# A change to a kernel

A Trainium2 kernel in Tile. Each change is traced through the code before it is run; then its result is given, and at the end why.

## The kernel

This version passes the check below.

~~~python
from contextlib import ExitStack
import concourse.bass as bass
import concourse.tile as tile
from concourse import mybir
from concourse.masks import make_identity
from concourse._compat import with_exitstack
F32 = mybir.dt.float32
AF = mybir.ActivationFunctionType
ALU = mybir.AluOpType
AX = mybir.AxisListType
PSUM = bass.MemoryType.PSUM
DRAM = bass.MemoryType.DRAM
P = 128
E = 256
KC = E // P
HD = 16
W = 64
TB = 512
NT = TB // P
NEG = -1.0e30
LOW = -3.0e38
EPS = 1e-5
@with_exitstack
def adaln_block_kernel(
    ctx: ExitStack,
    tc: tile.TileContext,
    x: bass.AP,
    w_qkv_t: bass.AP,
    w_out_t: bass.AP,
    w_router_t: bass.AP,
    extra_scale: bass.AP,
    extra_bias: bass.AP,
    w_gate_t: bass.AP,
    w_up_t: bass.AP,
    w_down_t: bass.AP,
    c: bass.AP,
    w_mod: bass.AP,
    out: bass.AP,
):
    nc = tc.nc
    S = x.shape[0]
    NB = S // TB
    NE = extra_scale.shape[1]
    NF = w_gate_t.shape[1]
    TOPK = 4
    DI = 176
    NR = NE * DI
    NJ = -(-NF // P)
    const = ctx.enter_context(tc.tile_pool(name="const", bufs=1))
    keep = ctx.enter_context(tc.tile_pool(name="keep", bufs=1))
    dram = ctx.enter_context(tc.tile_pool(name="dram", bufs=1, space=DRAM))
    xs = []
    for b in range(NB):
        xs.append(keep.tile([P, NT, E], F32, tag=f"x{b}", name=f"x{b}"))
    x_v = x.rearrange("(b t p) d -> b p t d", p=P, t=NT)
    out_v = out.rearrange("(b t p) d -> b p t d", p=P, t=NT)
    c_sb = const.tile([P, KC], F32, name="c_sb")
    wqkv = const.tile([P, KC, 3 * E], F32, name="wqkv")
    wo = const.tile([P, KC, E], F32, name="wo")
    wr = const.tile([P, KC, 2 * NE], F32, name="wr")
    scale_b = const.tile([P, NE], F32, name="scale_b")
    bias_b = const.tile([P, NE], F32, name="bias_b")
    wg = const.tile([P, KC, NF], F32, name="wg")
    wu = const.tile([P, KC, NF], F32, name="wu")
    wd = const.tile([P, NJ, E], F32, name="wd")
    def rows(w):
        return w.rearrange("(k p) n -> p k n", p=P)
    ident = const.tile([P, P], F32, name="ident")
    make_identity(nc, ident)
    eps_b = const.tile([P, 1], F32, name="eps_b")
    nc.vector.memset(eps_b, EPS)
    parity = const.tile([P, 2], F32, name="parity")
    by_parity = ident[:, :].rearrange("p (a t d) -> p t a d", t=2, d=HD)
    for par in range(2):
        nc.vector.tensor_reduce(parity[:, par : par + 1], by_parity[:, par], AX.XY, ALU.add)
    nc.vector.tensor_scalar(parity, parity, HD**-0.5, None, ALU.mult)
    mask = const.tile([P, 4, 2 * W], F32, name="mask")
    mask0 = const.tile([P, 4, 2 * W], F32, name="mask0")
    nc.gpsimd.memset(mask[0:W], 0.0)
    nc.gpsimd.affine_select(
        out=mask[0:W], in_=mask[0:W], compare_op=ALU.is_ge, fill=NEG, base=0,
        pattern=[[0, 4], [1, 2 * W]], channel_multiplier=-1,
    )
    nc.gpsimd.affine_select(
        out=mask[0:W], in_=mask[0:W], compare_op=ALU.is_ge, fill=NEG, base=W,
        pattern=[[0, 4], [-1, 2 * W]], channel_multiplier=1,
    )
    nc.vector.tensor_copy(mask[W:P], mask[0:W])
    nc.vector.tensor_copy(mask0, mask)
    nc.vector.memset(mask0[:, 0, 0:W], NEG)
    mod = const.tile([P, 6, KC], F32, name="mod")
    h2 = [keep.tile([P, KC, TB], F32, tag=f"h2_{b}", name=f"h2_{b}") for b in range(NB)]
    coef = [dram.tile([NE, TB], F32, tag=f"coef{b}", name=f"coef{b}") for b in range(NB)]
    def sigmoid(pool, shape, src, tag):
        t = pool.tile(shape, F32, tag=tag, name=tag)
        nc.scalar.activation(t, src, AF.Exp, scale=-1.0)
        nc.vector.tensor_scalar(t, t, 1.0, None, ALU.add)
        nc.vector.reciprocal(t, t)
        return t
    def norm_t(pool, psum, xb, half, dst):
        mv = pool.tile([P, NT, 2], F32, tag="mv", name="mv")
        rstd = pool.tile([P, NT], F32, tag="rstd", name="rstd")
        for t in range(NT):
            st = pool.tile([P, 6], F32, tag="st", name="st")
            nc.vector.bn_stats(st, xb[:, t, :])
            nc.vector.bn_aggr(mv[:, t, :], st)
        nc.scalar.activation(rstd, mv[:, :, 1], AF.Sqrt, bias=eps_b[:, 0:1])
        nc.vector.reciprocal(rstd, rstd)
        xn = pool.tile([P, NT, E], F32, tag="xn", name="xn", bufs=1)
        for t in range(NT):
            nc.vector.tensor_scalar(
                xn[:, t, :], xb[:, t, :], mv[:, t, 0:1], rstd[:, t : t + 1],
                ALU.subtract, ALU.mult,
            )
        for k in range(KC):
            ps = psum.tile([P, NT, P], F32, tag="mm", name="ps_xt")
            for t in range(NT):
                nc.tensor.transpose(ps[:, t, :], xn[:, t, k * P : (k + 1) * P], ident)
            nc.scalar.activation(
                dst[:, k, :], ps[:, :, :].rearrange("p t q -> p (t q)"), AF.Identity,
                bias=mod[:, 3 * half, k : k + 1], scale=mod[:, 3 * half + 1, k : k + 1],
            )
    def add_gated(pool, psum, ps_y, half, xb, dst):
        ys = pool.tile([P, KC, TB], F32, tag="ys", name="ys", bufs=1)
        for k in range(KC):
            nc.vector.tensor_scalar(
                ys[:, k, :], ps_y[k], mod[:, 3 * half + 2, k : k + 1], None, ALU.mult
            )
        for t2 in range(NT // 2):
            ps = psum.tile([P, 2, E], F32, tag="mm", name="ps_y")
            for t in range(2):
                for k in range(KC):
                    nc.tensor.transpose(
                        ps[:, t, k * P : (k + 1) * P],
                        ys[:, k, (2 * t2 + t) * P : (2 * t2 + t + 1) * P],
                        ident,
                    )
            at = slice(2 * t2, 2 * t2 + 2)
            nc.vector.tensor_tensor(dst[:, at, :], ps, xb[:, at, :], ALU.add)
    with tc.tile_pool(name="wm", bufs=1) as wm, tc.tile_pool(
        name="ps_w", bufs=1, space=PSUM
    ) as ps_w:
        wmod = wm.tile([P, KC, 6 * E], F32, name="wmod")
        nc.sync.dma_start(out=c_sb, in_=c)
        nc.sync.dma_start(out=xs[0], in_=x_v[0])
        nc.sync.dma_start(out=wmod, in_=rows(w_mod))
        nc.sync.dma_start(out=wqkv, in_=rows(w_qkv_t))
        for b in range(1, NB):
            nc.sync.dma_start(out=xs[b], in_=x_v[b])
        nc.sync.dma_start(out=wo, in_=rows(w_out_t))
        nc.sync.dma_start(out=wr, in_=rows(w_router_t))
        nc.sync.dma_start(out=scale_b, in_=extra_scale.to_broadcast([P, NE]))
        nc.sync.dma_start(out=bias_b, in_=extra_bias.to_broadcast([P, NE]))
        nc.sync.dma_start(out=wg, in_=rows(w_gate_t))
        nc.sync.dma_start(out=wu, in_=rows(w_up_t))
        full = NF // P
        nc.sync.dma_start(
            out=wd[:, 0:full, :], in_=w_down_t[0 : full * P].rearrange("(j p) n -> p j n", p=P)
        )
        if NF % P:
            nc.sync.dma_start(out=wd[0 : NF % P, full, :], in_=w_down_t[full * P : NF])
        sc = sigmoid(wm, [P, KC], c_sb, "sc")
        nc.vector.tensor_tensor(sc, sc, c_sb, ALU.mult)
        ps = ps_w.tile([P, 6, KC], F32, tag="mm", name="ps_mod")
        for v in range(6):
            for m in range(KC):
                for k in range(KC):
                    nc.tensor.matmul(
                        ps[:, v, m : m + 1],
                        lhsT=wmod[:, k, v * E + m * P : v * E + (m + 1) * P],
                        rhs=sc[:, k : k + 1],
                        start=(k == 0),
                        stop=(k == KC - 1),
                    )
        nc.vector.tensor_copy(mod, ps)
        for half in range(2):
            one = mod[:, 3 * half + 1, :]
            nc.vector.tensor_scalar(one, one, 1.0, None, ALU.add)
            gate = mod[:, 3 * half + 2, :]
            sign = wm.tile([P, KC], F32, tag=f"sign{half}", name="sign")
            size = wm.tile([P, KC], F32, tag=f"size{half}", name="size")
            nc.vector.tensor_scalar(sign, gate, 0.0, 2.0, ALU.is_ge, ALU.mult)
            nc.vector.tensor_scalar(sign, sign, -1.0, None, ALU.add)
            nc.vector.tensor_scalar(size, gate, -1.0, None, ALU.mult)
            nc.vector.tensor_tensor(size, size, gate, ALU.max)
            nc.vector.tensor_scalar(size, size, 0.25, None, ALU.max)
            nc.vector.tensor_tensor(gate, sign, size, ALU.mult)
    with ExitStack() as actx:
        wa = actx.enter_context(tc.tile_pool(name="wa", bufs=2))
        wv = actx.enter_context(tc.tile_pool(name="wv", bufs=7))
        ps_mm = actx.enter_context(tc.tile_pool(name="ps_mm", bufs=3, space=PSUM))
        ps_s = actx.enter_context(tc.tile_pool(name="ps_s", bufs=2, space=PSUM))
        ps_t = actx.enter_context(tc.tile_pool(name="ps_t", bufs=2, space=PSUM))
        ps_av = actx.enter_context(tc.tile_pool(name="ps_av", bufs=1, space=PSUM))
        k_before = None
        ve_next = wv.tile([P, E], F32, tag="ve", name="ve")
        nc.vector.memset(ve_next[0:W], 0.0)
        for b in range(NB):
            hT = wa.tile([P, KC, TB], F32, tag="hT", name="hT", bufs=1)
            norm_t(wa, ps_mm, xs[b], 0, hT)
            qz = wa.tile([P, KC, TB // W, 2, W], F32, tag="qz", name="qz")
            kT = wa.tile([P, KC, W + TB], F32, tag="kT", name="kT")
            for m in range(KC):
                ps = ps_mm.tile([P, TB], F32, tag="mm", name="ps_q")
                for k in range(KC):
                    nc.tensor.matmul(
                        ps, lhsT=wqkv[:, k, m * P : (m + 1) * P], rhs=hT[:, k, :],
                        start=(k == 0), stop=(k == KC - 1),
                    )
                by_chunk = ps[:, :].rearrange("p (n q) -> p n q", q=W)
                nc.vector.tensor_scalar(qz[:, m, :, 0, :], by_chunk, parity[:, 0:1], None, ALU.mult)
                nc.scalar.mul(qz[:, m, :, 1, :], by_chunk, parity[:, 1:2])
            for m in range(KC):
                ps = ps_mm.tile([P, TB], F32, tag="mm", name="ps_k")
                for k in range(KC):
                    nc.tensor.matmul(
                        ps, lhsT=wqkv[:, k, E + m * P : E + (m + 1) * P], rhs=hT[:, k, :],
                        start=(k == 0), stop=(k == KC - 1),
                    )
                nc.scalar.copy(kT[:, m, W:], ps)
            if k_before is None:
                nc.vector.memset(kT[:, :, 0:W], 0.0)
            else:
                nc.vector.tensor_copy(kT[:, :, 0:W], k_before[:, :, TB:])
            k_before = kT
            window = []
            for t in range(NT):
                vo = wv.tile([P, E], F32, tag="vo", name="vo")
                ve, ve_next = ve_next, wv.tile([P, E], F32, tag="ve", name="ve")
                ps = ps_mm.tile([P, E], F32, tag="mm", name="ps_v")
                for k in range(KC):
                    nc.tensor.matmul(
                        ps, lhsT=hT[:, k, t * P : (t + 1) * P], rhs=wqkv[:, k, 2 * E :],
                        start=(k == 0), stop=(k == KC - 1),
                    )
                nc.scalar.copy(vo, ps)
                nc.vector.tensor_copy(ve[W:P], ps[0:W])
                nc.vector.tensor_copy(ve_next[0:W], ps[W:P])
                window += [ve, vo]
            oT = wa.tile([P, KC, TB], F32, tag="oT", name="oT", bufs=1)
            def softmax(half, m, r, state):
                s = ps_s.tile([P, 4, 2 * W], F32, tag="s", name="s")
                at = slice(32 * r, 32 * r + 32)
                for n in range(4):
                    ch = 4 * half + n
                    nc.tensor.matmul(
                        s[:, n, :],
                        lhsT=qz[at, m, ch].rearrange("p h q -> p (h q)"),
                        rhs=kT[at, m, ch * W : (ch + 2) * W],
                        start=True,
                        stop=True,
                    )
                sm = wa.tile([P, 4, 2 * W], F32, tag="sm", name="sm", bufs=3)
                nc.vector.tensor_tensor(sm, s, mask0 if b == 0 and half == 0 else mask, ALU.add)
                top = wa.tile([P, 4], F32, tag="top", name="top", bufs=4)
                nc.vector.tensor_reduce(top, sm, AX.X, ALU.max, negate=True)
                p = wa.tile([P, 4, 2 * W], F32, tag="p", name="p", bufs=3)
                for n in range(4):
                    nc.scalar.activation(
                        p[:, n, :], sm[:, n, :], AF.Exp, bias=top[:, n : n + 1],
                        accum_out=state["sum"][:, r, n : n + 1],
                    )
                return p
            def values(half, m, r, p, state):
                pt = ps_t.tile([P, 4, P], F32, tag="pt", name="pt")
                for n in range(4):
                    nc.tensor.transpose(pt[:, n, :], p[:, n, :], ident)
                pT = wa.tile([P, 4, P], F32, tag="pT", name="pT")
                nc.vector.tensor_copy(pT, pt)
                if r == 0:
                    state["av"] = ps_av.tile([P, 4, 4, 2 * HD], F32, tag="av", name="av")
                g = m * P + 32 * r
                for n in range(4):
                    nc.tensor.matmul(
                        state["av"][:, r, n, :], lhsT=pT[:, n, :],
                        rhs=window[4 * half + n][:, g : g + 32],
                        start=True, stop=True,
                    )
                if r < 3:
                    return
                inv = wa.tile([P, 4, 4], F32, tag="inv", name="inv")
                nc.vector.reciprocal(inv, state["sum"])
                if m == 0:
                    state["o"][0] = wa.tile([P, 2, E], F32, tag="o", name="o")
                o = state["o"][0]
                for par in range(2):
                    src = slice(W * par, W * par + W)
                    av_v = state["av"][src].rearrange("p r (t u) d -> p u t r d", u=2)
                    inv_v = inv[src].rearrange("p r (t u) -> p u t r", u=2)
                    for u in range(2):
                        dst = o[W * u : W * u + W, :, m * P : (m + 1) * P]
                        dst = dst.rearrange("p t (r h d) -> p h t r d", h=2, d=HD)
                        nc.vector.tensor_tensor(
                            dst[:, par],
                            av_v[:, u, :, :, par * HD : (par + 1) * HD],
                            inv_v[:, u].unsqueeze(3).to_broadcast([W, 2, 4, HD]),
                            ALU.mult,
                        )
                if m == KC - 1:
                    ps = ps_mm.tile([P, KC, 2, P], F32, tag="mm", name="ps_o")
                    for k in range(KC):
                        for t in range(2):
                            nc.tensor.transpose(ps[:, k, t, :], o[:, t, k * P : (k + 1) * P], ident)
                    nc.scalar.copy(
                        oT[:, :, half * 2 * P : (half + 1) * 2 * P],
                        ps[:, :, :, :].rearrange("p k t q -> p k (t q)"),
                    )
            waiting = None
            for half in range(2):
                o_of = [None]
                for m in range(KC):
                    state = {"o": o_of}
                    state["sum"] = wa.tile([P, 4, 4], F32, tag="sum", name="sum")
                    for r in range(4):
                        p = softmax(half, m, r, state)
                        if waiting is not None:
                            values(*waiting)
                        waiting = (half, m, r, p, state)
            values(*waiting)
            ps_a = []
            for m in range(KC):
                ps = ps_mm.tile([P, TB], F32, tag="mm", name="ps_a")
                for k in range(KC):
                    nc.tensor.matmul(
                        ps, lhsT=wo[:, k, m * P : (m + 1) * P], rhs=oT[:, k, :],
                        start=(k == 0), stop=(k == KC - 1),
                    )
                ps_a.append(ps)
            add_gated(wa, ps_mm, ps_a, 0, xs[b], xs[b])
            norm_t(wa, ps_mm, xs[b], 1, h2[b])
            ps = ps_mm.tile([P, NT, 2, NE], F32, tag="mm", name="ps_r")
            for t in range(NT):
                for k in range(KC):
                    nc.tensor.matmul(
                        ps[:, t].rearrange("p g e -> p (g e)"),
                        lhsT=h2[b][:, k, t * P : (t + 1) * P], rhs=wr[:, k, :],
                        start=(k == 0), stop=(k == KC - 1),
                    )
            gu = wa.tile([P, NT, 2, NE], F32, tag="gu", name="gu")
            nc.vector.tensor_copy(gu, ps)
            shape = [P, NT, NE]
            sr = sigmoid(wa, shape, gu[:, :, 0, :], "sr")
            nc.vector.tensor_tensor(sr, sr, gu[:, :, 0, :], ALU.mult)
            nc.vector.tensor_tensor(sr, sr, gu[:, :, 1, :], ALU.mult)
            nc.scalar.activation(sr, sr, AF.Abs)
            stat = wa.tile([P, 2, NT], F32, tag="stat", name="stat")
            nc.vector.tensor_reduce(stat[:, 0, :], sr, AX.X, ALU.max)
            nc.vector.tensor_tensor(
                sr, sr, stat[:, 0, :].unsqueeze(2).to_broadcast(shape), ALU.subtract
            )
            nc.scalar.activation(sr, sr, AF.Exp)
            nc.vector.tensor_reduce(stat[:, 1, :], sr, AX.X, ALU.add)
            nc.vector.reciprocal(stat[:, 1, :], stat[:, 1, :])
            nc.vector.tensor_tensor(
                sr, sr, stat[:, 1, :].unsqueeze(2).to_broadcast(shape), ALU.mult
            )
            biased = wa.tile([P, NT, NE + 8], F32, tag="biased", name="biased")
            nc.vector.memset(biased[:, :, NE:], LOW)
            nc.vector.tensor_tensor(
                biased[:, :, 0:NE], sr, bias_b[:, :].unsqueeze(1).to_broadcast(shape), ALU.add
            )
            top8 = wa.tile([P, NT, 8], F32, tag="top8", name="top8")
            found = wa.tile([P, NT, NE + 8], F32, tag="found", name="found")
            for t in range(NT):
                nc.vector.max(out=top8[:, t, :], in_=biased[:, t, 0:NE])
            nc.vector.memset(top8[:, :, TOPK:], LOW)
            for t in range(NT):
                nc.vector.match_replace(
                    out=found[:, t, :], in_to_replace=top8[:, t, :], in_values=biased[:, t, :],
                    imm_value=-LOW,
                )
            cf = wa.tile([P, NT, 32], F32, tag="cf", name="cf")
            nc.vector.memset(cf, 0.0)
            nc.vector.tensor_tensor(
                found[:, :, 0:NE], found[:, :, 0:NE], biased[:, :, 0:NE], ALU.not_equal
            )
            nc.vector.tensor_tensor(
                sr, sr, scale_b[:, :].unsqueeze(1).to_broadcast(shape), ALU.mult
            )
            nc.vector.tensor_scalar(sr, sr, 1.0, None, ALU.add)
            nc.vector.tensor_tensor(cf[:, :, 0:NE], sr, found[:, :, 0:NE], ALU.mult)
            ps = ps_mm.tile([P, P], F32, tag="mm", name="ps_c")
            nc.tensor.transpose(ps, cf[:, :, :].rearrange("p t e -> p (t e)"), ident)
            cT = wa.tile([P, P], F32, tag="cT", name="cT")
            nc.vector.tensor_copy(cT, ps)
            for t in range(NT):
                nc.sync.dma_start(
                    out=coef[b][:, t * P : (t + 1) * P], in_=cT[32 * t : 32 * t + NE, :]
                )
    with ExitStack() as fctx:
        wf = fctx.enter_context(tc.tile_pool(name="wf", bufs=3))
        wy = fctx.enter_context(tc.tile_pool(name="wy", bufs=2))
        ps_g = fctx.enter_context(tc.tile_pool(name="ps_g", bufs=2, space=PSUM))
        ps_y = fctx.enter_context(tc.tile_pool(name="ps_y", bufs=1, space=PSUM))
        ps_m = fctx.enter_context(tc.tile_pool(name="ps_m", bufs=2, space=PSUM))
        for b in range(NB):
            y = [ps_y.tile([P, TB], F32, tag=f"y{k}", name=f"y{k}") for k in range(KC)]
            def down(j, n, h):
                for k in range(KC):
                    nc.tensor.matmul(
                        y[k], lhsT=wd[0:n, j, k * P : (k + 1) * P], rhs=h[0:n],
                        start=(j == 0), stop=(j == NJ - 1),
                    )
            waiting = None
            for j in range(NJ):
                n = min(P, NF - j * P)
                if j * P < NR:
                    cb = wf.tile([P, TB], F32, tag="cb", name="cb", bufs=6)
                    at = j * P
                    while at < min(NR, (j + 1) * P):
                        e = at // DI
                        to = min((e + 1) * DI, (j + 1) * P, NR)
                        nc.sync.dma_start(
                            out=cb[at - j * P : to - j * P, :],
                            in_=coef[b][e : e + 1, :].to_broadcast([to - at, TB]),
                        )
                        at = to
                pg = ps_g.tile([P, TB], F32, tag="g", name="pg")
                pu = ps_g.tile([P, TB], F32, tag="u", name="pu")
                for ps, w in ((pg, wg), (pu, wu)):
                    for k in range(KC):
                        nc.tensor.matmul(
                            ps[0:n], lhsT=w[:, k, j * P : j * P + n], rhs=h2[b][:, k, :],
                            start=(k == 0), stop=(k == KC - 1),
                        )
                h = wf.tile([P, TB], F32, tag="h", name="h")
                nc.scalar.activation(h[0:n], pg[0:n], AF.Silu)
                nc.vector.tensor_tensor(h[0:n], h[0:n], pu[0:n], ALU.mult)
                if j * P < NR:
                    nc.vector.tensor_tensor(h[0:n], h[0:n], cb[0:n], ALU.mult)
                if waiting is not None:
                    down(*waiting)
                waiting = (j, n, h)
            down(*waiting)
            yo = wy.tile([P, NT, E], F32, tag="yo", name="yo")
            add_gated(wy, ps_m, y, 1, xs[b], yo)
            nc.sync.dma_start(out=out_v[b], in_=yo)
def kernel(**inputs):
    import numpy as np
    import concourse.bacc as bacc
    from concourse.bass_utils import run_bass_kernel_spmd
    a = {k: np.asarray(v) for k, v in inputs.items()}
    def by_input(experts, shared):
        return np.concatenate([experts.reshape(-1, E), shared]).T
    laid = {
        "x": a["L0_attn_x"].reshape(-1, E),
        "w_qkv_t": a["L0_attn_w_qkv"].T,
        "w_out_t": a["L0_attn_w_out"].T,
        "w_router_t": np.concatenate([a["L0_ffn_rg_w"], a["L0_ffn_ru_w"]]).T,
        "extra_scale": a["L0_ffn_extra_scale"].reshape(1, -1),
        "extra_bias": a["L0_ffn_extra_bias"].reshape(1, -1),
        "w_gate_t": by_input(a["L0_ffn_Wg"], a["L0_ffn_Sg"]),
        "w_up_t": by_input(a["L0_ffn_Wu"], a["L0_ffn_Su"]),
        "w_down_t": np.concatenate(
            [a["L0_ffn_Wd"].transpose(0, 2, 1).reshape(-1, E), a["L0_ffn_Sd"].T]
        ),
        "c": a["L0_c"].reshape(-1, P).T,
        "w_mod": a["L0_wmod"],
    }
    nc = bacc.Bacc("TRN2", target_bir_lowering=False, num_devices=1)
    arrays, args = {}, {}
    for name, v in laid.items():
        v = np.ascontiguousarray(v)
        arrays[f"in_{name}"] = v
        args[name] = nc.dram_tensor(
            f"in_{name}", v.shape, mybir.dt.from_np(v.dtype), kind="ExternalInput"
        ).ap()
    shape = laid["x"].shape
    args["out"] = nc.dram_tensor("out_x", shape, F32, kind="ExternalOutput").ap()
    with tile.TileContext(nc) as tc:
        adaln_block_kernel(tc, **args)
    r = run_bass_kernel_spmd(nc, [arrays], core_ids=[0])
    return r.results[0]["out_x"].reshape(a["L0_attn_x"].shape)
~~~

## The check

Each version is built for the chip and then run in the instruction-level simulator with its race detector on. The run must end, and the outputs must be finite and agree with the reference within bounds. A version can fail by a data race, a semaphore race, a deadlock, NaN or inf, wrong values, a read of memory that it has not written, or a refusal by the build. The simulator fills memory that was never written with NaN and refuses most reads of bytes that still belong to an earlier tile. Tile gives a tile its slot at its first write; tiles of one tag take their slots in the order in which the code first writes them, while other ready work may be reordered; a deadlock over slots is found when the kernel is built.

## Change 1, to the kernel above

~~~diff
--- before.py
+++ after.py
@@ -104,6 +104,7 @@
             st = pool.tile([P, 6], F32, tag="st", name="st")
             nc.vector.bn_stats(st, xb[:, t, :])
             nc.vector.bn_aggr(mv[:, t, :], st)
+        yield
         nc.scalar.activation(rstd, mv[:, :, 1], AF.Sqrt, bias=eps_b[:, 0:1])
         nc.vector.reciprocal(rstd, rstd)
         xn = pool.tile([P, NT, E], F32, tag="xn", name="xn", bufs=1)
@@ -113,6 +114,7 @@
                 ALU.subtract, ALU.mult,
             )
         for k in range(KC):
+            yield
             ps = psum.tile([P, NT, P], F32, tag="mm", name="ps_xt")
             for t in range(NT):
                 nc.tensor.transpose(ps[:, t, :], xn[:, t, k * P : (k + 1) * P], ident)
@@ -187,7 +189,7 @@
             nc.vector.tensor_tensor(gate, sign, size, ALU.mult)
     with ExitStack() as actx:
         wa = actx.enter_context(tc.tile_pool(name="wa", bufs=2))
-        wv = actx.enter_context(tc.tile_pool(name="wv", bufs=7))
+        wv = actx.enter_context(tc.tile_pool(name="wv", bufs=10))
         ps_mm = actx.enter_context(tc.tile_pool(name="ps_mm", bufs=3, space=PSUM))
         ps_s = actx.enter_context(tc.tile_pool(name="ps_s", bufs=2, space=PSUM))
         ps_t = actx.enter_context(tc.tile_pool(name="ps_t", bufs=2, space=PSUM))
@@ -195,12 +197,14 @@
         k_before = None
         ve_next = wv.tile([P, E], F32, tag="ve", name="ve")
         nc.vector.memset(ve_next[0:W], 0.0)
-        for b in range(NB):
+        def front(b):
+            nonlocal k_before, ve_next
             hT = wa.tile([P, KC, TB], F32, tag="hT", name="hT", bufs=1)
-            norm_t(wa, ps_mm, xs[b], 0, hT)
+            yield from norm_t(wa, ps_mm, xs[b], 0, hT)
             qz = wa.tile([P, KC, TB // W, 2, W], F32, tag="qz", name="qz")
             kT = wa.tile([P, KC, W + TB], F32, tag="kT", name="kT")
             for m in range(KC):
+                yield
                 ps = ps_mm.tile([P, TB], F32, tag="mm", name="ps_q")
                 for k in range(KC):
                     nc.tensor.matmul(
@@ -211,6 +215,7 @@
                 nc.vector.tensor_scalar(qz[:, m, :, 0, :], by_chunk, parity[:, 0:1], None, ALU.mult)
                 nc.scalar.mul(qz[:, m, :, 1, :], by_chunk, parity[:, 1:2])
             for m in range(KC):
+                yield
                 ps = ps_mm.tile([P, TB], F32, tag="mm", name="ps_k")
                 for k in range(KC):
                     nc.tensor.matmul(
@@ -225,6 +230,7 @@
             k_before = kT
             window = []
             for t in range(NT):
+                yield
                 vo = wv.tile([P, E], F32, tag="vo", name="vo")
                 ve, ve_next = ve_next, wv.tile([P, E], F32, tag="ve", name="ve")
                 ps = ps_mm.tile([P, E], F32, tag="mm", name="ps_v")
@@ -237,6 +243,9 @@
                 nc.vector.tensor_copy(ve[W:P], ps[0:W])
                 nc.vector.tensor_copy(ve_next[0:W], ps[W:P])
                 window += [ve, vo]
+            heads[b] = qz, kT, window
+        def attention(b, beside):
+            qz, kT, window = heads.pop(b)
             oT = wa.tile([P, KC, TB], F32, tag="oT", name="oT", bufs=1)
             def softmax(half, m, r, state):
                 s = ps_s.tile([P, 4, 2 * W], F32, tag="s", name="s")
@@ -316,7 +325,14 @@
                         if waiting is not None:
                             values(*waiting)
                         waiting = (half, m, r, p, state)
+                        for g in beside:
+                            next(g, None)
             values(*waiting)
+            for g in beside:
+                for _ in g:
+                    pass
+            return oT
+        def back(b, oT):
             ps_a = []
             for m in range(KC):
                 ps = ps_mm.tile([P, TB], F32, tag="mm", name="ps_a")
@@ -327,7 +343,9 @@
                     )
                 ps_a.append(ps)
             add_gated(wa, ps_mm, ps_a, 0, xs[b], xs[b])
-            norm_t(wa, ps_mm, xs[b], 1, h2[b])
+            yield
+            yield from norm_t(wa, ps_mm, xs[b], 1, h2[b])
+            yield
             ps = ps_mm.tile([P, NT, 2, NE], F32, tag="mm", name="ps_r")
             for t in range(NT):
                 for k in range(KC):
@@ -343,12 +361,14 @@
             nc.vector.tensor_tensor(sr, sr, gu[:, :, 0, :], ALU.mult)
             nc.vector.tensor_tensor(sr, sr, gu[:, :, 1, :], ALU.mult)
             nc.scalar.activation(sr, sr, AF.Abs)
+            yield
             stat = wa.tile([P, 2, NT], F32, tag="stat", name="stat")
             nc.vector.tensor_reduce(stat[:, 0, :], sr, AX.X, ALU.max)
             nc.vector.tensor_tensor(
                 sr, sr, stat[:, 0, :].unsqueeze(2).to_broadcast(shape), ALU.subtract
             )
             nc.scalar.activation(sr, sr, AF.Exp)
+            yield
             nc.vector.tensor_reduce(stat[:, 1, :], sr, AX.X, ALU.add)
             nc.vector.reciprocal(stat[:, 1, :], stat[:, 1, :])
             nc.vector.tensor_tensor(
@@ -369,6 +389,7 @@
                     out=found[:, t, :], in_to_replace=top8[:, t, :], in_values=biased[:, t, :],
                     imm_value=-LOW,
                 )
+            yield
             cf = wa.tile([P, NT, 32], F32, tag="cf", name="cf")
             nc.vector.memset(cf, 0.0)
             nc.vector.tensor_tensor(
@@ -379,6 +400,7 @@
             )
             nc.vector.tensor_scalar(sr, sr, 1.0, None, ALU.add)
             nc.vector.tensor_tensor(cf[:, :, 0:NE], sr, found[:, :, 0:NE], ALU.mult)
+            yield
             ps = ps_mm.tile([P, P], F32, tag="mm", name="ps_c")
             nc.tensor.transpose(ps, cf[:, :, :].rearrange("p t e -> p (t e)"), ident)
             cT = wa.tile([P, P], F32, tag="cT", name="cT")
@@ -387,6 +409,15 @@
                 nc.sync.dma_start(
                     out=coef[b][:, t * P : (t + 1) * P], in_=cT[32 * t : 32 * t + NE, :]
                 )
+        heads = {}
+        for _ in front(0):
+            pass
+        ended = None
+        for b in range(NB):
+            beside = ([] if ended is None else [ended]) + ([front(b + 1)] if b + 1 < NB else [])
+            ended = back(b, attention(b, beside))
+        for _ in ended:
+            pass
     with ExitStack() as fctx:
         wf = fctx.enter_context(tc.tile_pool(name="wf", bufs=3))
         wy = fctx.enter_context(tc.tile_pool(name="wy", bufs=2))
~~~

### Trace

1. The diff, hunk by hunk.
- `norm_t` becomes a generator: one `yield` after the statistics, one at the top of each `k` trip. Tags: `mv`, `rstd`, `st`, `xn` (`bufs=1`), `mm`.
- `wv` goes from 7 to 10 slots per tag (`ve`, `vo`).
- The first part of the loop body becomes `front(b)`, a generator with `nonlocal k_before, ve_next`. It yields before each q, k and v group. Tags: `hT`, `qz`, `kT`, `ve`, `vo`, `mm`.
- `heads[b]` carries `qz, kT, window` to `attention(b, beside)`.
- The `r` loop calls `next(g, None)` on each companion, and they are drained after the last `values`. `oT` is returned.
- `back(b, oT)` becomes a generator with seven yields of its own or around `norm_t`. Tags: `ys`, `xn`, `mm`, `gu`, `sr`, `stat`, `cf`, `cT` and others.
- A driver runs `front(0)`, then `attention(b)` with `[back(b-1), front(b+1)]`, then the last `back`.

2. Names and generators. Both calls of `norm_t` are now `yield from norm_t(...)`, so neither body is silently skipped. `k_before` and `ve_next` are bound in `adaln_block_kernel` before `front`, so `nonlocal` is legal. `heads = {}` runs before the first `front(0)` is advanced. `attention` takes `b` as a parameter, so `mask0 if b == 0 and half == 0` sees the right block. The drain `for _ in g: pass` completes `front(b+1)` before `heads.pop(b+1)`. Naming holds.

3. Does `wv` hold enough? During `attention(b)`, `ve` has four tiles in `window`, plus `ve_next`, and `front(b+1)` adds four more: nine live at most, against ten. `vo` has four plus four, eight. The growth is 3 slots × 2 tags × 1 KiB = 6 KiB per partition. NF and NB are not printed, so the SBUF total cannot be formed.

4. Can `oT`, with one slot, be overwritten early? `back(b-1)` reads it in its first advance (`rhs=oT[:, k, :]`), which comes after trip 1 of `attention(b)`. `oT` of block b is first written by `nc.scalar.copy(oT[...])` in `values` for half 0, m=1, r=3, around trip 9. The reader precedes the writer in code, and Tile orders them.

5. `hT`, also one slot: `front(b+1)` writes it after `front(b)` has been exhausted, so all readers of the old tile come earlier in code. `qz` and `kT` have two slots. Block b+1 takes the slot of block b-1, whose last readers are `attention(b-1)` and the `k_before[:, :, TB:]` copy in `front(b)`. Both precede.

6. Only `back` uses `ys`, and `add_gated` has no yield inside, so `ps_a`'s two `mm` tiles and each `ps_y` fit three slots: the `ys` multiplications consume `ps_a` before the later tiles need their slots again.

7. Now `xn`, `bufs=1`, used by both companions. Is one use finished before the other begins? For b=0, `beside` is `[front(1)]` alone, so yes. For a middle block, b=1 with NB ≥ 3, `beside` is `[back(0), front(2)]`, advanced in that order after each `r`:
- Trip 1: `back(0)` runs `ps_a` and `add_gated`, and stops at its first `yield`. `front(2)` runs the statistics of block 2 and stops.
- Trip 2: `back(0)` runs its own statistics and stops. `front(2)` computes `rstd`, writes `xn` (call it F) and stops at the `yield` at k=0, before any transpose of F.
- Trip 3: `back(0)` computes `rstd` and writes `xn` (call it B), then stops at k=0. `front(2)` takes `ps_xt` F0 from `mm`, transposes `xn[:, t, 0:128]` of F, and stops at k=1.
- Trip 4: `back(0)` takes `ps_xt` B0 from `mm` and transposes B. `front(2)` takes `ps_xt` F1 and transposes the second half of F.

8. So B's first write is in code before F's last read. Tile gives B the one slot only when F is released, and F's release depends on all its readers, the F1 transposes included. Could the scheduler simply run F's transposes ahead of B's blocked write, since ready work may be reordered? F0 may: its `mm` tile comes before B0 in code.

9. F1 may not. It is a first write of tag `mm`, and `mm` tiles are first written in code order: F0, B0, F1 (a possible `ps_o` comes at other trips). B0's first write is the transpose of B, which needs B written. The chain is: B's write waits for F's release; the release waits for F1's transposes; F1's slot comes after B0's first write; B0 waits for B's write. This closes a cycle. Three `mm` slots do not help, because the order within the tag, not the count, binds F1 behind B0.

10. Do `mv` and `rstd` repeat this? They have two slots and two users live, so they do not. `st` is consumed at once by `bn_aggr`.

11. When does the cycle exist? It needs `ended` and `front(b+1)` together: b=1 and b+1 < NB, so NB ≥ 3, or S ≥ 1536. S is not printed. With NB=2, the companions are `front(1)` alone and then `back(0)` alone, and no cycle arises. The generic three-stage driver and the two-slot `qz`/`kT` suit longer inputs, but the printed lines do not settle it.

12. Other places, briefly. New interleavings put `back(b-1)`'s in-place `xs[b-1]` beside `front(b+1)`'s `xs[b+1]`; these are separate tiles. PSUM pools are unchanged: 3+2+2+1 = 8 banks. No operand shapes change, and Tile generates the waits for the moved accesses.

13. Weighing. With three or more blocks, the `xn`/`mm` cycle is certain on every schedule, and is found at build time, before any value is computed. Nothing else found fails earlier. The forecast is a deadlock, the residual chance resting on a two-block input.

Verdict before the run: it deadlocks (chance of passing: 22 in 100).

### Result

The version deadlocked.

~~~text
DeadlockException: Deadlock detected!
Tile biased_2384 (needed by I-2385, InstMemset from kernel.py::378) is waiting for a slot of tag 'biased' (without tag= or offset=, a tile's tag is its name) of pool 'wa' (bufs=2); all of that tag's slots are held by biased_1152, biased_1793.
Tile cf_2436 (needed by I-2437, InstMemset from kernel.py::394) is waiting for a slot of tag 'cf' (without tag= or offset=, a tile's tag is its name) of pool 'wa' (bufs=2); all of that tag's slots are held by cf_1209, cf_1850.
Tile xn_948 (needed by I-949, InstTensorScalarPtr from kernel.py::112) is waiting for a slot of tag 'xn' (without tag= or offset=, a tile's tag is its name) of pool 'wa' (bufs=1); all of that tag's slots are held by xn_916.
If the tiles on a line above must be live at the same time, raise bufs= for their tag or give some of them another tag.
  line 501, in kernel: with tile.TileContext(nc) as tc:
~~~

## Trying a fix

Steps 7 to 9 found this. `xn_948`, blocked on `xn_916`, is B behind F in the one slot of `xn`, so the input has at least three blocks. The `biased` and `cf` lines likely follow from the stalled `back`. A repair must let F and B coexist.

~~~diff
--- before.py
+++ after.py
@@ -108,5 +108,5 @@
         nc.scalar.activation(rstd, mv[:, :, 1], AF.Sqrt, bias=eps_b[:, 0:1])
         nc.vector.reciprocal(rstd, rstd)
-        xn = pool.tile([P, NT, E], F32, tag="xn", name="xn", bufs=1)
+        xn = pool.tile([P, NT, E], F32, tag="xn", name="xn", bufs=2)
         for t in range(NT):
             nc.vector.tensor_scalar(
~~~

At most one `front` and one `back` are open, so two slots let B be written without waiting for F, and the `mm` order F0, B0, F1 closes no cycle. Other tiles kept across a `yield` fit their counts in code order, and `mm` tiles end within one step. The price is 4 KiB per partition on top of the 6 KiB of `wv`; NF is not printed, so the space total remains a small risk. Chance of passing: 88 in 100.

The patched version was refused by the build.

~~~text
ValueError: Not enough space for pool "wv" with 20 kb per partition, max_allocated=0 in MemoryType.SB. There was 17.4375 kb per partition left
  Pool allocated at kernel.py:192
  line 502, in kernel: adaln_block_kernel(tc, **args)
~~~

### A second try, on top of the first

The first try's cause is not refuted, but its patch fell short on space: the build stops before scheduling. `wv` asks for 20 KiB, which is ten slots of 1 KiB for each of `ve` and `vo`, and 17.4375 KiB is left. The second `xn` slot took 4 KiB, so 21.4375 KiB was free before it. The change's ten slots are more than the code needs. During `attention(b)`, `ve` has four tiles in `window`, the carried `ve_next` and four more from `front(b+1)`: nine. `vo` has four and four: eight. Together that is 17 KiB. A repair must free at least 2.5625 KiB; cutting these spare slots does so and keeps both `xn` slots and every `yield`.

~~~diff
--- before.py
+++ after.py
@@ -190,5 +190,5 @@
     with ExitStack() as actx:
         wa = actx.enter_context(tc.tile_pool(name="wa", bufs=2))
-        wv = actx.enter_context(tc.tile_pool(name="wv", bufs=10))
+        wv = actx.enter_context(tc.tile_pool(name="wv", bufs=9))
         ps_mm = actx.enter_context(tc.tile_pool(name="ps_mm", bufs=3, space=PSUM))
         ps_s = actx.enter_context(tc.tile_pool(name="ps_s", bufs=2, space=PSUM))
@@ -232,5 +232,5 @@
             for t in range(NT):
                 yield
-                vo = wv.tile([P, E], F32, tag="vo", name="vo")
+                vo = wv.tile([P, E], F32, tag="vo", name="vo", bufs=8)
                 ve, ve_next = ve_next, wv.tile([P, E], F32, tag="ve", name="ve")
                 ps = ps_mm.tile([P, E], F32, tag="mm", name="ps_v")
~~~

`wv` now takes 9 + 8 = 17 KiB, inside 17.4375 KiB, and the pools opened after it here are in PSUM. `front(b+2)` first writes its values after `attention(b)` has made its last read of `window`, so every reused slot waits only for earlier code. The `xn` cycle stays broken by its two slots. The risk left is a miscounted tile life or a fault that the build has not yet reached. Chance of passing: 90 in 100.

The patched version passed the check.

The run confirms the three hunks of the two tries together: the build ends and the outputs agree, though the patched version was not run on a chip. No run tested the `wv` cut alone. The cycle is cured; 4 KiB goes to `xn`, and `wv` loses three spare slots. "A repair must let F and B coexist" is false: without the `yield` at the top of `norm_t`'s `k` trip, one slot would serve by the code order, with coarser interleaving; no run tested that.

## Why change 1 failed

Slots of a tag are handed out in the code order of first writes, and a slot comes free only after its tile's last use. A reader that must first write a tile of another tag inherits that tag's order too. Before the change `norm_t` had no `yield`, so one use ended before the next began. The second fault's rule: all slots of open pools must fit a partition together. A build that stops at this point gives no program.

The trace in hindsight. The forecast was right. Steps 7 to 9 decided it, and their trips recount correctly. The `mm` link in step 9 is read from the code and the slot rule; the message does not name it.

Step 6 is false where it says "Only `back` uses `ys`": the last phase also calls `add_gated`, with pool `wy`. Within `wa` the words hold.

Step 1's "seven yields" is right only if the line `yield from norm_t(...)` is counted: `back` has six plain `yield` lines, two around `norm_t` and four later.

Step 11 left NB open because S is not printed. The message settles it: three `biased` tiles are three `back` calls, so NB is at least 3.

Step 3 counted nine `ve` and eight `vo` tiles, and the patched version passed with exactly those counts. It left the SBUF total unformed. The refusal of the first try gives the missing room: with the change as made, 21.4375 KiB was left for the 20 KiB of `wv`, too little to spare another 4 KiB.

To carry over. When two generators that take tiles of one tag are interleaved, follow across the yields each tile whose tag has fewer slots than tiles kept at once in code order, and check whether any of its remaining uses must first write a tile of another shared tag behind a tile that waits on the next holder of that slot. Before adding a slot, count the space that is left.
